# A change to a kernel

A Trainium2 kernel in raw Bass for eight cores. Each change is traced through the code before it is run; then its result is given, and at the end why.

## The inputs

From the reference program:

~~~python
kernel_name = 'mk_conv_preact_d1_conv_nchw96_1f175a'
_drawn_inputs = setup_inputs
def setup_inputs(seed: int = 0):
    np.random.seed(seed)
    _w = jnp.asarray
    def _rec_inputs():
        import jax
        import jax.numpy as jnp
        _gk = jax.random.key(seed)
        x = -0.0002221 + 1 * jax.random.normal(jax.random.fold_in(_gk, 1), (4, 96, 256, 256), jnp.float32)
        return x
    x = _rec_inputs()
    def _L0_conv_setup():
        import jax, jax.numpy as jnp
        import numpy as np
        from jax import lax
        DIM = 96
        HID = int(DIM * 2.0)
        C2 = HID * 2
        P = 8
        B, H, W = (4, 256, 256)
        def _dwconv(x, w):
            return lax.conv_general_dilated(x, w, window_strides=(1, 1), padding='SAME', feature_group_count=x.shape[1], dimension_numbers=('NCHW', 'OIHW', 'NCHW'))
        key = jax.random.key(seed)
        ks = jax.random.split(key, 7)
        x = jax.random.normal(ks[0], (B, DIM, H, W), dtype=jnp.float32)
        w_in = jax.random.normal(ks[1], (C2, DIM), dtype=jnp.float32) * (1.0 / np.sqrt(DIM))
        w_dw = jax.random.normal(ks[2], (C2, 1, 3, 3), dtype=jnp.float32) * (1.0 / 3.0)
        w_dw3 = jax.random.normal(ks[3], (HID, 1, 3, 3), dtype=jnp.float32) * (1.0 / 3.0)
        w_dw5 = jax.random.normal(ks[4], (HID, 1, 5, 5), dtype=jnp.float32) * (1.0 / 5.0)
        fft_filt = jnp.ones((C2, 1, 1, P, P // 2 + 1), dtype=jnp.float32)
        w_out = jax.random.normal(ks[5], (DIM, HID), dtype=jnp.float32) * (1.0 / np.sqrt(HID))
        return {'x': x, 'w_in': w_in, 'w_dw': w_dw, 'w_dw3': w_dw3, 'w_dw5': w_dw5, 'fft_filt': fft_filt, 'w_out': w_out}
    _L0_conv_all = _L0_conv_setup()
    _L0_conv_in = {k: v for k, v in _L0_conv_all.items() if k in ('w_in', 'w_dw', 'w_dw3', 'w_dw5', 'fft_filt', 'w_out', )}
    del _L0_conv_all
    return {
        "x": x,
        "L0_conv_w_in": _L0_conv_in["w_in"],
        "L0_conv_w_dw": _L0_conv_in["w_dw"],
        "L0_conv_w_dw3": _L0_conv_in["w_dw3"],
        "L0_conv_w_dw5": _L0_conv_in["w_dw5"],
        "L0_conv_fft_filt": _L0_conv_in["fft_filt"],
        "L0_conv_w_out": _L0_conv_in["w_out"],
    }
def setup_inputs(seed=0):
    import zlib
    import numpy as np
    out = dict(_drawn_inputs(seed))
    spreads = {'L0_conv_fft_filt': (1.0, 0.2)}
    factors = {}
    for name, (base, spread) in spreads.items():
        noise = np.random.default_rng([zlib.crc32(name.encode()), seed]).standard_normal(out[name].shape)
        drawn = base * np.exp(spread * noise) if base else spread * noise
        out[name] = jnp.asarray(drawn.astype(out[name].dtype))
    for name, factor in factors.items():
        out[name] = (out[name] * factor).astype(out[name].dtype)
    return out
~~~

## The kernel

This version passes the check below.

~~~python
from contextlib import ExitStack
import concourse.bass as bass
from concourse import mybir
F32 = mybir.dt.float32
F32R = mybir.dt.float32r
ALU = mybir.AluOpType
AF = mybir.ActivationFunctionType
B, DIM, H, W = 4, 96, 256, 256
NCORES = 2 * B
HID = 2 * DIM
C2 = 2 * HID
CT = C2 // 128
HALF = H // 2
P8 = 8
F64 = P8 * P8
NR = HALF // P8 + 1
NM = W // P8
NPATCH = NR * NM
NT = HALF // P8
NJ = W // 16 + 1
OFF = 3
TILES = NT * NJ
ABOVE = ((2, 1), (2, 0))
BESIDE = ((0, 3), (0, 4), (2, 1), (2, 0))
KFEAT = 112
NROW, NSIDE, NTOP = 14 * P8, 4 * P8, 48
SIDE = P8 + NSIDE
WIDE = 68
PIECE = 4
PIECES = (NROW + NSIDE + NTOP) // PIECE
CHUNK = 96
COLUMNS = tuple(range(0, NM, 2)) + tuple(range(1, NM, 2))
OWN = NM * NT
KEPT = TILES - NT
GROW = 128 * KEPT + NTOP * NM
EPS = 1e-5
def wait(eng, sem, value):
    if value > 0:
        eng.wait_ge(sem, value)
def dram(tensor, offset, dims):
    return bass.AP(tensor.tensor, offset, dims)
def view(ap, start, dims):
    return bass.AP(ap.tensor, ap.offset + start, [list(ap.ap[0])] + dims)
def stage_spectra(nc, io, keep):
    STEP = 1024
    NSTEP = (H - NR * P8) * W // STEP
    GP = 16
    GROUPS = NPATCH // 2 // GP
    UNIT = 8
    UNITS = NPATCH // 2 // UNIT
    X_RING, P_RING = 5, 4
    PART = NR * P8 / H
    with ExitStack() as ctx:
        sb = lambda name, shape, dt=F32: ctx.enter_context(nc.sbuf_tensor(name, shape, dt))
        sem = lambda name: ctx.enter_context(nc.semaphore(name))
        ps = ctx.enter_context(nc.psum_tensor("psA", [128, 8, 512], F32))
        U_RING = 3
        MEAN, VAR, BIAS, FEAT, FILT = 6, 7, 6, 6, 7
        xhat, w_parts = keep["xhat"], keep["w_parts"]
        xs = sb("xs", [DIM, X_RING, STEP])
        xp = sb("xp", [128, P_RING, GP, DIM])
        stats_rest = sb("stats_rest", [DIM, NSTEP * STEP // 512, 6])
        stats_wave = sb("stats_wave", [DIM, UNITS, 6])
        squares = sb("squares", [DIM, 2 * UNIT, F64 - 1])
        power_act = sb("power_act", [DIM, UNITS // 2])
        stats_zero = sb("stats_zero", [DIM, 2, 6])
        mv = sb("mv", [DIM, 3, 2])
        small = sb("small", [DIM, 14])
        part = sb("part", [DIM, 1])
        mean, power, var, dev, vin, ve, sd, r, step, scale, shift, spread, gap, var_p = (small[:, k:k + 1] for k in range(14))
        power_odd = sb("power_odd", [DIM, 1])[:]
        w_in = sb("w_in", [DIM, C2])
        w_scaled = sb("w_scaled", [DIM, C2])
        group = sb("group", [DIM, DIM])
        mix = sb("mix", [40, F64])
        filt = sb("filt", [40, C2])
        sel3, sel5 = sb("sel3", [81, KFEAT]), sb("sel5", [75, 3, KFEAT])
        q3 = sb("q3", [81, 2, HID])
        q5 = sb("q5", [75, 2, 3, HID])
        dft = sb("dft", [128, 128])
        dft_in = sem("dft_in")
        params = sem("params")
        x_in = [sem(f"x_in{k}") for k in range(X_RING)]
        xp_in = [sem(f"xp_in{k}") for k in range(P_RING)]
        x_used, zero_used = sem("x_used"), sem("zero_used")
        waves_used = [sem("waves_used_dve"), sem("waves_used_act")]
        products = sem("products")
        feat_ps, feat_sb = sem("feat_ps"), sem("feat_sb")
        spectra, kept = sem("spectra"), sem("kept")
        channel, g_mean, g_in, g_var = sem("channel"), sem("g_mean"), sem("g_in"), sem("g_var")
        var_eps, root, shifts, bias_ps = sem("var_eps"), sem("root"), sem("shifts"), sem("bias_ps")
        vchain = sem("vchain")
        block = ctx.enter_context(nc.Block())
        PARAMS = 11
        @block.sync
        def _(sp):
            def load_patches(g):
                wait(sp, spectra, (g - P_RING + 1) * (GP // UNIT))
                sp.dma_start(xp[:, g % P_RING], io["x_patches"][:, g * GP:(g + 1) * GP]).then_inc(xp_in[g % P_RING], 16)
            sp.dma_start(dft[:], io["dft"]).then_inc(dft_in, 16)
            for g in range(P_RING - 1):
                load_patches(g)
            for dst, src in ((q3[:, 0], io["q3a"]), (q3[:, 1], io["q3b"]), (q5[:, 0], io["q5a"]), (q5[:, 1], io["q5b"]),
                             (sel3[:], io["sel3"]), (sel5[:], io["sel5"]), (mix[:], io["mix"]), (filt[:], io["filt"]),
                             (w_in[:], io["w_in"]), (group[:], io["group"]),
                             (xhat[DIM:DIM + 1].rearrange("p f n -> p (f n)"), io["bias_row"])):
                sp.dma_start(dst, src).then_inc(params, 16)
            for g in range(P_RING - 1, GROUPS):
                load_patches(g)
        @block.vector
        def _(v):
            def chain(ins):
                chain.n += 1
                ins.then_inc(vchain, 1)
                v.wait_ge(vchain, chain.n)
            chain.n = 0
            def rest(n):
                v.wait_ge(x_in[n % X_RING], 16 * (n // X_RING + 1))
                for j in range(STEP // 512):
                    ins = v.bn_stats(stats_rest[:, n * (STEP // 512) + j, :], xs[:, n % X_RING, j * 512:(j + 1) * 512])
                ins.then_inc(x_used, 1)
            def waves(u):
                v.wait_ge(kept, u + 1)
                for h in range(2):
                    ins = v.bn_stats(stats_wave[:, u + h, :],
                                     ps[0:DIM, 2 * (u % U_RING) + h].rearrange("p (n f) -> p n f", f=F64)[:, :, 1:])
                ins.then_inc(waves_used[0], 1)
            def zero_frequency(h):
                v.wait_ge(kept, (h + 1) * UNITS // 2)
                v.bn_stats(stats_zero[:, h, :], xhat[0:DIM, 0, h * NPATCH // 2:(h + 1) * NPATCH // 2]).then_inc(zero_used, 1)
            v.memset(part[:], PART)
            for n in range(GROUPS):
                for u in range(n * GP // UNIT, (n + 1) * GP // UNIT):
                    if u % 2 == 0:
                        waves(u)
                    if u < NSTEP:
                        rest(u)
                    if u == NSTEP:
                        v.wait_ge(x_used, NSTEP)
                        v.bn_aggr(mv[:, 0], stats_rest[:].rearrange("p a b -> p (a b)"))
                    if u == UNITS // 2 + 1:
                        zero_frequency(0)
                if n == 2:
                    v.wait_ge(params, 16 * PARAMS)
                    v.tensor_tensor(q3[:, 0], q3[:, 0], q3[:, 1], ALU.mult).then_inc(products, 1)
                    v.tensor_tensor(q5[:, 0], q5[:, 0], q5[:, 1], ALU.mult).then_inc(products, 1)
            zero_frequency(1)
            v.wait_ge(waves_used[0], UNITS // 2)
            v.wait_ge(waves_used[1], UNITS // 2)
            v.bn_aggr(mv[:, 1], stats_wave[:].rearrange("p a b -> p (a b)"))
            v.tensor_reduce(power_odd, power_act[:], mybir.AxisListType.X, ALU.add)
            v.wait_ge(zero_used, 2)
            chain(v.bn_aggr(mv[:, 2], stats_zero[:].rearrange("p a b -> p (a b)")))
            (mean_rest, var_rest), (mean_wave, var_wave), (mean_zero, var_zero) = ((mv[:, k, 0:1], mv[:, k, 1:2]) for k in range(3))
            v.scalar_tensor_tensor(gap, mean_zero, 1 / P8, mean_rest, ALU.mult, ALU.subtract)
            v.scalar_tensor_tensor(power, mean_wave, mean_wave, var_wave, ALU.mult, ALU.add)
            chain(v.scalar_tensor_tensor(var_p, power_odd, (F64 - 1) / 2 / (UNITS // 2 * 2 * UNIT * (F64 - 1)), var_zero, ALU.mult, ALU.add))
            v.scalar_tensor_tensor(mean, gap, PART, mean_rest, ALU.mult, ALU.add).then_inc(channel, 1)
            v.scalar_tensor_tensor(spread, gap, gap, part[:], ALU.mult, ALU.mult)
            chain(v.scalar_tensor_tensor(var_p, power, (F64 - 1) / 2, var_p, ALU.mult, ALU.add))
            chain(v.tensor_scalar(spread, spread, var_rest, 1 - PART, ALU.add, ALU.mult))
            chain(v.scalar_tensor_tensor(var, var_p, PART / F64, spread, ALU.mult, ALU.add))
            v.wait_ge(channel, 1)
            v.wait_ge(g_mean, 1)
            chain(v.tensor_tensor(dev, mean, ps[0:DIM, MEAN, 0:1], ALU.subtract))
            v.scalar_tensor_tensor(vin, dev, dev, var, ALU.mult, ALU.add).then_inc(g_in, 1)
            v.wait_ge(g_var, 1)
            v.tensor_scalar(ve, ps[0:DIM, VAR, 0:1], EPS, None, ALU.add).then_inc(var_eps, 1)
            v.wait_ge(root, 1)
            chain(v.reciprocal(r, sd))
            v.wait_ge(var_eps, 1)
            chain(v.scalar_tensor_tensor(step, r, r, ve, ALU.mult, ALU.mult))
            chain(v.tensor_scalar(step, step, -0.5, 1.5, ALU.mult, ALU.add))
            chain(v.tensor_tensor(scale, r, step, ALU.mult))
            v.scalar_tensor_tensor(shift, ps[0:DIM, MEAN, 0:1], -float(P8), scale, ALU.mult, ALU.mult).then_inc(shifts, 1)
            chain(v.tensor_scalar(w_scaled[:], w_in[:], scale, None, ALU.mult))
            chain(v.tensor_copy(w_parts[0][0:DIM], w_scaled[:]))
            v.tensor_tensor(w_parts[1][0:DIM], w_scaled[:], w_parts[0][0:DIM].bitcast(F32), ALU.subtract)
            v.wait_ge(bias_ps, 1)
            chain(v.tensor_copy(w_parts[0][DIM:DIM + 1], ps[0:1, BIAS, 0:C2]))
            v.tensor_tensor(w_parts[1][DIM:DIM + 1], ps[0:1, BIAS, 0:C2], w_parts[0][DIM:DIM + 1].bitcast(F32), ALU.subtract)
        @block.gpsimd
        def _(pool):
            for n in range(NSTEP):
                wait(pool, x_used, n - X_RING + 1)
                pool.dma_start(xs[:, n % X_RING], io["x_rest"][:, n * STEP:(n + 1) * STEP]).then_inc(x_in[n % X_RING], 16)
        @block.tensor
        def _(pe):
            pe.wait_ge(dft_in, 16)
            for u in range(UNITS):
                g, at = divmod(u * UNIT, GP)
                if at == 0:
                    pe.wait_ge(xp_in[g % P_RING], 16 * (g // P_RING + 1))
                wait(pe, kept, u - U_RING + 1)
                wait(pe, waves_used[(u - U_RING) % 2], (u - U_RING) // 2 + 1)
                for n in range(UNIT):
                    ins = pe.matmul(ps[0:DIM, 2 * (u % U_RING) + n // 4, n % 4 * 128:(n % 4 + 1) * 128], xp[:, g % P_RING, at + n], dft[:],
                                    start=True, stop=True)
                ins.then_inc(spectra, 1)
                if u == 10:
                    pe.wait_ge(products, 2)
                    pe.matmul(ps[0:KFEAT, FEAT, 0:HID], sel3[:], q3[:, 0], start=True, stop=True)
                    for k in range(3):
                        pe.matmul(ps[0:KFEAT, FEAT, HID:2 * HID], sel5[:, k], q5[:, 0, k], start=(k == 0), stop=(k == 2))
                    for ct in range(CT):
                        ins = pe.matmul(ps[:, FILT, ct * F64:(ct + 1) * F64], filt[:, ct * 128:(ct + 1) * 128], mix[:], start=True, stop=True)
                    ins.then_inc(feat_ps, 1)
            pe.wait_ge(feat_sb, 1)
            pe.wait_ge(channel, 1)
            pe.matmul(ps[0:DIM, MEAN, 0:1], group[:], mean, start=True, stop=True).then_inc(g_mean, 1)
            pe.wait_ge(g_in, 1)
            pe.matmul(ps[0:DIM, VAR, 0:1], group[:], vin, start=True, stop=True).then_inc(g_var, 1)
            pe.wait_ge(shifts, 1)
            pe.matmul(ps[0:1, BIAS, 0:C2], shift, w_in[:], start=True, stop=True).then_inc(bias_ps, 1)
        @block.scalar
        def _(act):
            for u in range(UNITS):
                act.wait_ge(spectra, u + 1)
                first = 2 * (u % U_RING)
                act.copy(xhat[0:DIM, :, 2 * UNIT * u:2 * UNIT * (u + 1)],
                         ps[0:DIM, first:first + 2].rearrange("p b (n f) -> p f (b n)", f=F64)).then_inc(kept, 1)
                if u % 2:
                    wait(act, waves_used[1], u // 2)
                    act.activation(squares[:], view(ps[0:DIM, first], 1, [[F64, 2 * UNIT], [1, F64 - 1]]), AF.Square,
                                   accum_out=power_act[:, u // 2:u // 2 + 1]).then_inc(waves_used[1], 1)
                if u == 14:
                    act.wait_ge(feat_ps, 1)
                    act.copy(keep["feat"][:, :, 0], ps[0:KFEAT, FEAT, 0:HID])
                    act.copy(keep["feat"][:, :, 1], ps[0:KFEAT, FEAT, HID:2 * HID])
                    act.copy(keep["filt"][:].rearrange("p c f -> p (c f)"), ps[:, FILT, 0:CT * F64]).then_inc(feat_sb, 1)
            act.wait_ge(var_eps, 1)
            act.activation(sd, ve, AF.Sqrt).then_inc(root, 1)
def stage_mix(nc, keep, scratch):
    FQ = 2
    STEPS = F64 // FQ
    HALVES = NPATCH // 2
    X_RING, Y_RING = 4, 6
    AHEAD = 2
    UNITS = 4
    PASSES = ((0, 0), (1, 0), (0, 1))
    with ExitStack() as ctx:
        sb = lambda name, shape, dt=F32: ctx.enter_context(nc.sbuf_tensor(name, shape, dt))
        sem = lambda name: ctx.enter_context(nc.semaphore(name))
        ps = ctx.enter_context(nc.psum_tensor("psB", [128, 8, 512], F32))
        xhat, w_parts = keep["xhat"], keep["w_parts"]
        xt = [sb(f"xt{k}", [DIM + 1, X_RING, FQ, NPATCH], F32R) for k in ("_high", "_low")]
        y = sb("y", [128, Y_RING, FQ, NPATCH])
        high_set, low_set, mixed = sem("high_set"), sem("low_set"), sem("mixed")
        copied = [sem("copied_dve"), sem("copied_act")]
        stored = [sem(f"y_stored{k}") for k in range(Y_RING)]
        block = ctx.enter_context(nc.Block())
        def copy_unit(eng, scaled, n):
            slot = n // FQ % Y_RING
            wait(eng, stored[slot], all_stored(slot, n // FQ // Y_RING))
            eng.wait_ge(mixed, n + 1)
            bank = 2 * (n % UNITS)
            filt = keep["filt"][:, n // FQ % CT, n // (CT * FQ) * FQ + n % FQ:][:, 0:1]
            scaled(y[:, slot, n % FQ].rearrange("p (h n) -> p h n", h=2), ps[:, bank:bank + 2, 0:HALVES], filt).then_inc(copied[n % 2], 1)
        runs = [[(max(ct * 128, s * HID), min((ct + 1) * 128, (s + 1) * HID), s) for s in range(2)] for ct in range(CT)]
        runs = [[run for run in group if run[0] < run[1]] for group in runs]
        def all_stored(slot, times):
            return 16 * times * len(runs[slot % CT])
        @block.sync
        def _(sp):
            for n in range(STEPS * CT):
                step, ct = divmod(n, CT)
                for k in range(2):
                    sp.wait_ge(copied[k], n + 1)
                for first, last, s in runs[ct]:
                    sp.dma_start(dram(scratch["y"], (((first - s * HID) * F64 + step * FQ) * 2 + s) * NPATCH,
                                      [[F64 * 2 * NPATCH, last - first], [2 * NPATCH, FQ], [1, NPATCH]]),
                                 y[first - ct * 128:last - ct * 128, n % Y_RING]).then_inc(stored[n % Y_RING], 16)
            for k in range(Y_RING):
                sp.wait_ge(stored[k], all_stored(k, STEPS * CT // Y_RING))
        @block.scalar
        def _(act):
            def high(h):
                wait(act, mixed, (h - X_RING + 1) * CT * FQ)
                act.copy(xt[0][:, h % X_RING], xhat[:, h * FQ:(h + 1) * FQ]).then_inc(high_set, 1)
            for h in range(AHEAD):
                high(h)
            for h in range(STEPS):
                for ct in range(CT):
                    copy_unit(act, lambda out, p, filt: act.activation(out, p, AF.Copy, scale=filt), (h * CT + ct) * FQ + 1)
                    if ct == 0 and h + AHEAD < STEPS:
                        high(h + AHEAD)
        @block.vector
        def _(v):
            def low(h):
                v.wait_ge(high_set, h + 1)
                v.tensor_tensor(xt[1][:, h % X_RING], xhat[:, h * FQ:(h + 1) * FQ], xt[0][:, h % X_RING].bitcast(F32), ALU.subtract).then_inc(low_set, 1)
            for h in range(AHEAD):
                low(h)
            for h in range(STEPS):
                for ct in range(CT):
                    copy_unit(v, lambda out, p, filt: v.tensor_scalar(out, p, filt, None, ALU.mult), (h * CT + ct) * FQ)
                    if ct == 1 and h + AHEAD < STEPS:
                        low(h + AHEAD)
        @block.tensor
        def _(pe):
            for n in range(STEPS * CT * FQ):
                h, ct, f = n // (CT * FQ), n // FQ % CT, n % FQ
                pe.wait_ge(low_set, h + 1)
                wait(pe, copied[n % 2], (n - UNITS) // 2 + 1)
                for i, (wk, xk) in enumerate(PASSES):
                    for half in range(2):
                        ins = pe.matmul(ps[:, 2 * (n % UNITS) + half, 0:HALVES], w_parts[wk][:, ct * 128:(ct + 1) * 128],
                                        xt[xk][:, h % X_RING, f, half * HALVES:(half + 1) * HALVES], start=(i == 0), stop=(i == 2))
                ins.then_inc(mixed, 1)
def stage_conv(nc, io, keep, scratch):
    PASSES = ((0, 0), (1, 0), (0, 1))
    D_RING, H_RING, L_RING = 3, 3, 2
    AHEAD = 2
    SMALL_RING = 3
    B_RING = 4
    MAKE_RING = 4
    O_RING = 3
    G_RING = 3
    TOPS = 16
    ROW, LEAD = 24, 8
    MAT = (4 * ROW + LEAD) * P8
    with ExitStack() as ctx:
        sb = lambda name, shape, dt=F32: ctx.enter_context(nc.sbuf_tensor(name, shape, dt))
        sem = lambda name: ctx.enter_context(nc.semaphore(name))
        ps = ctx.enter_context(nc.psum_tensor("psC", [128, 8, 512], F32))
        OUT, TOP = (0, O_RING), (6, 7)
        d = sb("d", [128, D_RING, 2, NPATCH])
        y_high = sb("y_high", [128, H_RING, 2, OWN], F32R)
        y_low = sb("y_low", [128, L_RING, 2, OWN], F32R)
        d_top = sb("d_top", [128, SMALL_RING, 2, NM])
        m_row = sb("m_row", [128, 2 * CHUNK, NROW])
        m_side = sb("m_side", [128, 2 * CHUNK, NSIDE])
        m_tops = sb("m_top", [128, 2 * CHUNK + 1, NTOP])
        m_top = m_tops[:, 0:2 * CHUNK]
        side_pad = sb("side_pad", [128, 2, P8 + 4 * (WIDE - P8)])
        mat = [sb(f"mat{k}", [128, 2, MAT], F32R) for k in ("_high", "_low")]
        shared = sb("shared", [128, B_RING * PIECE * 128])
        basis = shared[0:KFEAT].rearrange("p (n c f) -> p n c f", c=PIECE, f=128)
        gt = shared[:, 0:G_RING * TILES].rearrange("p (n a) -> p n a", a=TILES)
        TOP_AT, SIDE_AT = G_RING * TILES, G_RING * TILES + TOPS * NM
        gt_top = shared[0:NTOP, TOP_AT:SIDE_AT].rearrange("p (t m) -> p t m", m=NM)
        d_side = shared[:, SIDE_AT:SIDE_AT + SMALL_RING * 4 * NT].rearrange("p (n s b r) -> p n s b r", s=2, b=2, r=NT)
        clear = sem("clear_c")
        d_in = [sem(f"d_in{k}") for k in range(D_RING)]
        basis_in = [sem(f"basis_in{k}") for k in range(B_RING)]
        made_ps, made = sem("made_ps"), [sem("made_dve"), sem("made_act")]
        high_set, low_set = sem("high_set_c"), sem("low_set_c")
        mat_high, mat_low = sem("mat_high"), sem("mat_low")
        side_in, small_in, top_done = sem("side_in"), sem("small_in"), sem("top_done")
        side_set = sem("side_set")
        prod = [sem("prod_x1"), sem("prod_x2")]
        gelu_set, gated = sem("gelu_set"), sem("gated")
        top_gelu, top_gated = sem("top_gelu"), sem("top_gated")
        g_out = [sem(f"g_out{k}") for k in range(G_RING)]
        top_out = sem("top_out")
        CLEARS = 4
        block = ctx.enter_context(nc.Block())
        def keep_piece(eng, copy, n):
            k = n % PIECES
            eng.wait_ge(made_ps, n + 1)
            for store, first, size in ((m_row, 0, NROW), (m_side, NROW, NSIDE), (m_top, NROW + NSIDE, NTOP)):
                if first <= k * PIECE < first + size:
                    own_at = k * PIECE - first
                    out = store[:, :, own_at:own_at + PIECE]
            copy(out, view(ps[:], n % MAKE_RING * 1024, [[1, 2 * CHUNK], [256, PIECE]])).then_inc(made[n % 2], 1)
        def own_patches(t):
            return view(d[:, t % D_RING], 0, [[NPATCH, 2], [NR, NM], [1, NT]])
        def split(y, slot):
            return y[:, slot].rearrange("p s (m r) -> p s m r", r=NT)
        def own_rows(p):
            at = 2 * p % CHUNK
            return m_row[:, 2 * at:2 * at + 4]
        def padded(m, p):
            return view(m[:, p % 2], LEAD * P8, [[ROW * P8, 4], [1, NROW]])
        @block.sync
        def _(sp):
            def load(t):
                wait(sp, low_set, t - D_RING + 1)
                wait(sp, small_in, t - D_RING + 1)
                for par in range(2):
                    sp.dma_start(d[par * F64:(par + 1) * F64, t % D_RING].rearrange("p s n -> p (s n)")[:, 0:2 * NPATCH - 1],
                                 dram(scratch["y"], t * F64 * 2 * NPATCH + par, [[2 * NPATCH, F64], [1, 2 * NPATCH - 1]])).then_inc(d_in[t % D_RING], 16)
            def store(t):
                sp.wait_ge(gated, t + 1)
                left = OFF * P8
                sp.dma_start(dram(scratch["g"], t * GROW, [[KEPT, left], [1, KEPT]]), gt[0:left, t % G_RING, 0:KEPT]).then_inc(g_out[t % G_RING], 16)
                sp.dma_start(dram(scratch["g"], t * GROW + left * KEPT, [[KEPT, 128 - left], [1, KEPT]]),
                             gt[left:128, t % G_RING, NT:TILES]).then_inc(g_out[t % G_RING], 16)
                if t % TOPS == TOPS - 1:
                    sp.wait_ge(top_gated, t // TOPS + 1)
                    sp.dma_start(dram(scratch["g"], (t - TOPS + 1) * GROW + 128 * KEPT, [[NM, NTOP], [GROW, TOPS], [1, NM]]),
                                  gt_top).then_inc(top_out, 16)
            def load_basis(n):
                if n % PIECES == 0:
                    for k in range(G_RING):
                        wait(sp, g_out[k], 32 * (n // PIECES * CHUNK // G_RING))
                    wait(sp, top_out, 16 * (n // PIECES * CHUNK // TOPS))
                wait(sp, made_ps, n - B_RING + 1)
                sp.dma_start(basis[:, n % B_RING], io["basis"][n % PIECES]).then_inc(basis_in[n % B_RING], 16)
            for n in range(B_RING):
                load_basis(n)
            for t in range(D_RING - 1):
                load(t)
            for n in range(B_RING, PIECES):
                load_basis(n)
            for t in range(HID):
                if t + D_RING - 1 < HID:
                    load(t + D_RING - 1)
                if t:
                    store(t - 1)
                if t and t % CHUNK == 0:
                    for k in range(PIECES):
                        load_basis(t // CHUNK * PIECES + k)
            store(HID - 1)
            for k in range(G_RING):
                sp.wait_ge(g_out[k], 32 * (HID // G_RING))
            sp.wait_ge(top_out, 16 * (HID // TOPS))
        @block.tensor
        def _(pe):
            def make(n):
                pe.wait_ge(basis_in[n % B_RING], 16 * (n // B_RING + 1))
                wait(pe, made[n % 2], (n - MAKE_RING) // 2 + 1)
                chunk = n // PIECES
                for c in range(PIECE):
                    ins = pe.matmul(view(ps[:], n % MAKE_RING * 1024 + c * 256, [[1, 2 * CHUNK]]), basis[:, n % B_RING, c],
                                    keep["feat"][:, chunk * CHUNK:(chunk + 1) * CHUNK].rearrange("p t s -> p (t s)"), start=True, stop=True)
                ins.then_inc(made_ps, 1)
            def tiles(t, s):
                ch = 2 * (t % 2) + s
                out = ps[:, OUT[s] + t % O_RING, 0:TILES]
                parts = (y_high[:, t % H_RING, s], y_low[:, t % L_RING, s])
                for q, j in enumerate((1, 1, 0)):
                    start = (ch * ROW + 8 * q) * P8
                    for i, (mk, yk) in enumerate(PASSES):
                        pe.matmul(out[:, j * NT:(j + NJ - 1) * NT], mat[mk][:, t // 2 % 2, start:start + 128],
                                  parts[yk][:, q % 2 * (NJ - 1) * NT:(q % 2 + 1) * (NJ - 1) * NT],
                                  start=(q == 0 and i == 0), stop=False, skip_group_check=True)
            def side(t, s):
                out = ps[:, OUT[s] + t % O_RING, 0:TILES]
                at = (2 * (t % 2) + s) * (WIDE - P8)
                pe.matmul(view(out[0:WIDE], 0, [[(NJ - 1) * NT, 2], [1, NT]]), side_pad[:, t // 2 % 2, at:at + WIDE],
                          d_side[:, t % SMALL_RING, s], start=False, stop=True, skip_group_check=True).then_inc(prod[s], 1)
            def top(t, s):
                at, slot = t % TOPS * NM, 2 * (t % CHUNK) + s
                return pe.matmul(ps[0:2 * NTOP, TOP[s], at:at + NM], m_tops[:, slot:slot + 2], d_top[:, t % SMALL_RING, s], start=True, stop=True)
            for t in range(HID):
                if t % CHUNK == 0:
                    wait(pe, gated, t)
                    wait(pe, top_gated, t // TOPS)
                    for k in range(PIECES):
                        make(t // CHUNK * PIECES + k)
                    pe.wait_ge(clear, CLEARS)
                pe.wait_ge(mat_low, t // 2 + 1)
                pe.wait_ge(low_set, t + 1)
                pe.wait_ge(small_in, t + 1)
                wait(pe, gelu_set, t - O_RING + 1)
                tiles(t, 0)
                wait(pe, gated, t - O_RING + 1)
                tiles(t, 1)
                pe.wait_ge(side_set, t // 2 + 1)
                side(t, 0)
                side(t, 1)
                wait(pe, top_gated, t // TOPS)
                top(t, 0)
                top(t, 1).then_inc(top_done, 1)
        @block.scalar
        def _(act):
            def high(t):
                act.wait_ge(d_in[t % D_RING], 32 * (t // D_RING + 1))
                wait(act, prod[1], t - H_RING + 1)
                act.copy(split(y_high, t % H_RING), own_patches(t)).then_inc(high_set, 1)
            def matrices(p):
                act.wait_ge(made[0], (2 * p // CHUNK + 1) * PIECES // 2)
                wait(act, prod[1], 2 * (p - 1))
                act.copy(padded(mat[0], p), own_rows(p)).then_inc(mat_high, 1)
            def gelu(t):
                act.wait_ge(prod[0], t + 1)
                wait(act, g_out[t % G_RING], 32 * (t // G_RING))
                act.activation(gt[:, t % G_RING], ps[:, OUT[0] + t % O_RING, 0:TILES], AF.Gelu).then_inc(gelu_set, 1)
                if t % TOPS == TOPS - 1:
                    act.wait_ge(top_done, t + 1)
                    wait(act, top_out, 16 * (t // TOPS))
                    act.activation(gt_top.rearrange("p t m -> p (t m)"), ps[0:NTOP, TOP[0]], AF.Gelu).then_inc(top_gelu, 1)
            act.wait_ge(clear, CLEARS)
            for t in range(AHEAD):
                high(t)
            for t in range(HID):
                if t % CHUNK == 0:
                    for k in range(1, PIECES, 2):
                        keep_piece(act, act.copy, t // CHUNK * PIECES + k)
                    matrices(t // 2)
                if t + AHEAD < HID:
                    high(t + AHEAD)
                if t % 2 == 0 and (t + 2) % CHUNK:
                    matrices(t // 2 + 1)
                gelu(t)
        @block.vector
        def _(v):
            def low(t):
                v.wait_ge(high_set, t + 1)
                wait(v, prod[1], t - L_RING + 1)
                v.tensor_tensor(split(y_low, t % L_RING), own_patches(t), split(y_high, t % H_RING).bitcast(F32), ALU.subtract).then_inc(low_set, 1)
            def matrices(p):
                v.wait_ge(mat_high, p + 1)
                v.tensor_tensor(padded(mat[1], p), own_rows(p), padded(mat[0], p).bitcast(F32), ALU.subtract).then_inc(mat_low, 1)
            def gate(t):
                v.wait_ge(prod[1], t + 1)
                v.wait_ge(gelu_set, t + 1)
                v.scalar_tensor_tensor(gt[:, t % G_RING], ps[:, OUT[1] + t % O_RING, 0:TILES], 0.0, gt[:, t % G_RING], ALU.max, ALU.mult).then_inc(gated, 1)
                if t % TOPS == TOPS - 1:
                    v.wait_ge(top_gelu, t // TOPS + 1)
                    v.scalar_tensor_tensor(gt_top.rearrange("p t m -> p (t m)"), ps[0:NTOP, TOP[1]], 0.0,
                                           gt_top.rearrange("p t m -> p (t m)"), ALU.max, ALU.mult).then_inc(top_gated, 1)
            for t in range(HID):
                if t % CHUNK == 0:
                    for k in range(0, PIECES, 2):
                        keep_piece(v, v.tensor_copy, t // CHUNK * PIECES + k)
                    low(t)
                    matrices(t // 2)
                    low(t + 1)
                if t % CHUNK + AHEAD < CHUNK:
                    low(t + AHEAD)
                if t % 2 == 0 and (t + 2) % CHUNK:
                    matrices(t // 2 + 1)
                gate(t)
        @block.gpsimd
        def _(pool):
            for k in range(2):
                pool.memset(mat[k][:].bitcast(F32), 0.0).then_inc(clear, 1)
            pool.memset(side_pad[:], 0.0).then_inc(clear, 1)
            pool.memset(m_tops[:, 2 * CHUNK], 0.0).then_inc(clear, 1)
            pool.wait_ge(clear, CLEARS)
            for t in range(HID):
                if t % CHUNK == 0:
                    pool.wait_ge(made[0], (t // CHUNK + 1) * PIECES // 2)
                    pool.wait_ge(made[1], (t // CHUNK + 1) * PIECES // 2)
                if t % 2 == 0:
                    wait(pool, prod[1], t - 2)
                    at = 2 * (t % CHUNK)
                    pool.tensor_copy(view(side_pad[:, t // 2 % 2], P8, [[WIDE - P8, 4], [1, NSIDE]]), m_side[:, at:at + 4]).then_inc(side_set, 1)
                pool.wait_ge(d_in[t % D_RING], 32 * (t // D_RING + 1))
                wait(pool, top_done, t - SMALL_RING + 1)
                own, k = d[:, t % D_RING], t % SMALL_RING
                pool.tensor_copy(d_side[:, k], view(own, 0, [[NPATCH, 2], [(NM - 1) * NR, 2], [1, NT]])).then_inc(side_in, 1)
                pool.wait_ge(side_in, t + 1)
                pool.tensor_copy(d_top[0:64, k], own[0:64, :, 0:NR * (NM - 1) + 1:NR])
                first = lambda m: NR * m - 1
                pool.tensor_copy(d_top[64:128, k, :, 0:NM // 2], own[64:128, :, first(NM // 2):first(NM):NR])
                pool.tensor_copy(d_top[64:128, k, :, NM // 2:NM - 1], own[64:128, :, first(1):first(NM // 2):NR])
                pool.tensor_copy(d_top[64:128, k, :, NM - 1:NM], own[0:64, :, 0:1]).then_inc(small_in, 1)
                pool.wait_ge(small_in, t + 1)
def stage_out(nc, io, keep, scratch):
    STEP = 1024
    RING, P_RING = 6, 4
    spans = [(at, min(STEP, GROW - at)) for at in range(0, GROW, STEP)]
    with ExitStack() as ctx:
        sb = lambda name, shape: ctx.enter_context(nc.sbuf_tensor(name, shape, F32))
        sem = lambda name: ctx.enter_context(nc.semaphore(name))
        ps = ctx.enter_context(nc.psum_tensor("psD", [128, P_RING, STEP], F32))
        w_out = sb("w_out", [DIM, 2, DIM])
        g = sb("g", [DIM, RING, 2, STEP])
        xr = sb("xr", [DIM, RING, STEP])
        w_out_in = sem("w_out_in")
        g_in = [sem(f"gd_in{k}") for k in range(RING)]
        x_in = [sem(f"xd_in{k}") for k in range(RING)]
        rectified, summed, added = sem("rectified"), sem("summed"), sem("added")
        out_st = [sem(f"out_st{k}") for k in range(RING)]
        block = ctx.enter_context(nc.Block())
        @block.sync
        def _(sp):
            sp.dma_start(w_out[:], io["w_out"]).then_inc(w_out_in, 16)
            for n, (at, size) in enumerate(spans):
                k = n % RING
                wait(sp, summed, n - RING + 1)
                sp.dma_start(g[:, k, :, 0:size], dram(scratch["g"], at, [[GROW, DIM], [DIM * GROW, 2], [1, size]])).then_inc(g_in[k], 16)
                wait(sp, out_st[k], 16 * (n // RING))
                sp.dma_start(xr[:, k, 0:size], io["x_tiles"][:, at:at + size]).then_inc(x_in[k], 16)
        @block.scalar
        def _(act):
            def rectify(n):
                act.wait_ge(g_in[n % RING], 16 * (n // RING + 1))
                part = g[:, n % RING, :, 0:spans[n][1]]
                act.activation(part, part, AF.Relu).then_inc(rectified, 1)
            rectify(0)
            for n, (at, size) in enumerate(spans):
                if n + 1 < len(spans):
                    rectify(n + 1)
                act.wait_ge(added, n + 1)
                act.dma_start(io["out"][:, at:at + size], xr[:, n % RING, 0:size]).then_inc(out_st[n % RING], 16)
            for k in range(RING):
                act.wait_ge(out_st[k], 16 * len(range(k, len(spans), RING)))
        @block.tensor
        def _(pe):
            pe.wait_ge(w_out_in, 16)
            for n, (at, size) in enumerate(spans):
                pe.wait_ge(rectified, n + 1)
                wait(pe, added, n - P_RING + 1)
                for c in range(0, size, 512):
                    for kt in range(2):
                        ins = pe.matmul(ps[0:DIM, n % P_RING, c:c + 512], w_out[:, kt], g[:, n % RING, kt, c:c + 512], start=(kt == 0), stop=(kt == 1))
                ins.then_inc(summed, 1)
        @block.vector
        def _(v):
            for n, (at, size) in enumerate(spans):
                v.wait_ge(summed, n + 1)
                v.wait_ge(x_in[n % RING], 16 * (n // RING + 1))
                part = xr[:, n % RING, 0:size]
                v.tensor_tensor(part, ps[0:DIM, n % P_RING, 0:size], part, ALU.add).then_inc(added, 1)
def build(nc, io):
    with ExitStack() as ctx:
        sb = lambda name, shape: ctx.enter_context(nc.sbuf_tensor(name, shape, F32))
        keep = {"feat": sb("feat", [KFEAT, HID, 2])}
        scratch = {
            "y": nc.dram_tensor("y_d", [HID, F64 * 2 * NPATCH], F32).ap(),
            "g": nc.dram_tensor("g_d", [HID, GROW], F32).ap(),
        }
        with ExitStack() as early:
            keep["filt"] = early.enter_context(nc.sbuf_tensor("filt_f", [128, CT, F64], F32))
            keep["xhat"] = early.enter_context(nc.sbuf_tensor("xhat", [DIM + 1, F64, NPATCH], F32))
            keep["w_parts"] = [early.enter_context(nc.sbuf_tensor(f"w{k}", [DIM + 1, C2], F32R)) for k in ("_high", "_low")]
            stage_spectra(nc, io, keep)
            stage_mix(nc, keep, scratch)
        stage_conv(nc, io, keep, scratch)
        stage_out(nc, io, keep, scratch)
def frequencies():
    import numpy as np
    i = np.arange(P8)
    done, rows, mix = set(), [], []
    for u in range(P8):
        for v in range(P8 // 2 + 1):
            twin = (-u % P8, -v % P8)
            if (u, v) in done:
                continue
            done |= {(u, v), twin}
            angle = 2 * np.pi * (u * i[:, None] + v * i[None, :]) / P8
            take = np.zeros((P8, P8 // 2 + 1))
            if v in (0, P8 // 2):
                take[u, v] += 0.5
                take[twin[0], v] += 0.5
            else:
                take[u, v] = 1
            waves = [np.cos(angle) / P8] if twin == (u, v) else [np.cos(angle) * 2 ** 0.5 / P8, np.sin(angle) * 2 ** 0.5 / P8]
            rows += waves
            mix += [take] * len(waves)
    return np.array(rows).reshape(F64, F64), np.array(mix).reshape(F64, 40)
def feature_sums():
    import numpy as np
    sums = []
    for n, low in ((3, 1), (5, 0)):
        sel = np.zeros((3, 3, n, n, KFEAT), np.float32)
        for a, b, x, z in np.ndindex(3, 3, n, n):
            row, a2, b2 = sel[a, b, x, z], x + low, z + low
            row[(a + a2) * 7 + b + b2] = 1
            if (a, a2) in ABOVE:
                row[49 + 7 * ABOVE.index((a, a2)) + b + b2] = 1
            if (b, b2) in BESIDE:
                row[63 + 7 * BESIDE.index((b, b2)) + a + a2] = 1
            if (a, a2) in ABOVE and (b, b2) in BESIDE:
                row[91 + 4 * ABOVE.index((a, a2)) + BESIDE.index((b, b2))] = 1
        sums.append(sel.reshape(-1, KFEAT))
    return sums
def feature_basis(waves):
    import numpy as np
    taps = np.zeros((KFEAT, NROW + NSIDE + NTOP, 2, P8, P8))
    beside = {(W - 1, W - 1): 0, (W - 2, W - 1): 1, (0, 0): 2, (1, 0): 3}
    def put(col, r, i, j, d, e, above=None, side=None):
        if 0 <= d < 7 and 0 <= e < 7:
            taps[d * 7 + e, col, r, i, j] += 1
            if above is not None:
                taps[49 + 7 * above + e, col, r, i, j] -= 1
            if side is not None:
                taps[63 + 7 * side + d, col, r, i, j] -= 1
            if above is not None and side is not None:
                taps[91 + 4 * above + side, col, r, i, j] += 1
    for r, i, j in np.ndindex(2, P8, P8):
        for p in range(P8):
            for n in range(14):
                put((13 - n) * P8 + p, r, i, j, P8 * r + i - p, j - n + 6)
            for k, side in enumerate((3, 2, 0, 1)):
                if j == (0 if side > 1 else P8 - 1) and 0 <= P8 * r + i - p < 7:
                    taps[63 + 7 * side + P8 * r + i - p, NROW + k * P8 + p, r, i, j] -= 1
        for p in range(OFF):
            above = p if i == 0 and p < 2 else None
            for c in range(P8):
                put(NROW + NSIDE + p * P8 + c, r, i, j, i - p + OFF, P8 * r + j - c, above)
                out, at = (W - 5 + c, W - P8 + j) if c < 5 else (c - 5, j)
                if (c < 5) == (r == 0):
                    put(NROW + NSIDE + 24 + p * P8 + c, r, i, j, i - p + OFF, at - out + OFF, above, beside.get((out, at)))
    by_wave = np.einsum("kcrx,fx->kcrf", taps.reshape(KFEAT, -1, 2, F64), waves)
    return by_wave.reshape(KFEAT, PIECES, PIECE, 128).transpose(1, 0, 2, 3)
def constants():
    import numpy as np
    waves, take = frequencies()
    sum3, sum5 = feature_sums()
    values = {
        "group": np.kron(np.eye(DIM // 3), np.full((3, 3), 1 / 3)),
        "dft": np.kron(np.eye(2), waves.T),
        "mix": take.T,
        "sel3": sum3,
        "sel5": sum5.reshape(3, 75, KFEAT).transpose(1, 0, 2),
        "basis": feature_basis(waves),
        "bias_row": np.concatenate([np.ones((1, NPATCH)), np.zeros((1, (F64 - 1) * NPATCH))], 1),
    }
    return {k: np.ascontiguousarray(v, dtype=np.float32) for k, v in values.items()}
def tile_order(img):
    import numpy as np
    left = 16 - OFF
    wide = np.concatenate([img[:, :, W - left:], img, img[:, :, :OFF]], 2)
    tiles = wide[:, OFF:OFF + HALF].reshape(DIM, NT, P8, NJ, 16)[..., ::-1].transpose(0, 4, 2, 3, 1)
    tiles = np.concatenate([tiles[:, :OFF, :, :-1], tiles[:, OFF:, :, 1:]], 1).reshape(DIM, -1)
    right = wide[:, :OFF, 16:].reshape(DIM, OFF, NM, P8).transpose(0, 1, 3, 2)[..., COLUMNS].reshape(DIM, -1)
    corner = np.concatenate([img[:, :, W - 5:], img[:, :, :OFF]], 2)
    corner = np.repeat(corner[:, :OFF].reshape(DIM, OFF * P8, 1), NM, 2).reshape(DIM, -1)
    return np.ascontiguousarray(np.concatenate([tiles, right, corner], 1))
def image_order(out):
    import numpy as np
    kept = out[:, :128 * KEPT].reshape(DIM, 16, P8, NJ - 1, NT)
    tiles = np.zeros((DIM, 16, P8, NJ, NT), out.dtype)
    tiles[:, :OFF, :, :-1], tiles[:, OFF:, :, 1:] = kept[:, :OFF], kept[:, OFF:]
    tiles = tiles[:, ::-1].transpose(0, 4, 2, 3, 1).reshape(DIM, HALF, NJ * 16)[:, :, 16 - OFF:W + 16 - OFF]
    top = out[:, 128 * KEPT:].reshape(DIM, 2, OFF, P8, NM)
    rows = top[:, 0][..., np.argsort(COLUMNS)].transpose(0, 1, 3, 2).reshape(DIM, OFF, W)
    rows = np.concatenate([rows[:, :, :W - P8], top[:, 1, :, :, NM - 1]], 2)
    rows = np.concatenate([rows[:, :, W - OFF:], rows[:, :, :W - OFF]], 2)
    return np.concatenate([rows, tiles[:, :HALF - OFF]], 1)
def core_arrays(core, x, w_in, w_dw, w_dw3, w_dw5, filt, w_out):
    import numpy as np
    img, lower = x[core // 2], core % 2
    if lower:
        img, w_dw, w_dw3, w_dw5 = (a[..., ::-1, :] for a in (img, w_dw, w_dw3, w_dw5))
        filt = filt[..., -np.arange(P8) % P8, :]
    patches = img[:, :NR * P8].reshape(DIM, NR, P8, NM, P8).transpose(3, 1, 2, 4, 0)[list(COLUMNS)]
    dw = w_dw.reshape(2, HID, 9).transpose(0, 2, 1)
    dw3, dw5 = w_dw3.reshape(HID, 9).T, w_dw5.reshape(HID, 25).T
    q5 = lambda a: a.reshape(3, 75, HID).transpose(1, 0, 2)
    arrays = {
        "x_rest": img[:, NR * P8:].reshape(DIM, -1),
        "x_patches": patches.reshape(NPATCH // 2, 128, DIM).transpose(1, 0, 2),
        "x_tiles": tile_order(img),
        "w_in": w_in.T,
        "w_out": w_out.T.reshape(2, DIM, DIM).transpose(1, 0, 2),
        "filt": filt.reshape(C2, 40).T,
        "q3a": np.repeat(dw[0], 9, 0), "q3b": np.concatenate([dw3] * 9),
        "q5a": q5(np.repeat(dw[1], 25, 0)), "q5b": q5(np.concatenate([dw5] * 9)),
    }
    return {k: np.ascontiguousarray(v) for k, v in arrays.items()}
def kernel(x, L0_conv_w_in, L0_conv_w_dw, L0_conv_w_dw3, L0_conv_w_dw5, L0_conv_fft_filt, L0_conv_w_out):
    import numpy as np
    from concourse.bass_utils import run_bass_kernel_spmd
    weights = [np.asarray(a) for a in (L0_conv_w_in, L0_conv_w_dw, L0_conv_w_dw3, L0_conv_w_dw5, L0_conv_fft_filt, L0_conv_w_out)]
    x = np.asarray(x)
    fixed = constants()
    maps = [{f"in_{k}": v for k, v in {**core_arrays(core, x, *weights), **fixed}.items()} for core in range(NCORES)]
    nc = bass.Bass("TRN2", target_bir_lowering=False)
    io = {k[3:]: nc.dram_tensor(k, v.shape, F32, kind="ExternalInput").ap() for k, v in maps[0].items()}
    io["out"] = nc.dram_tensor("out_0", (DIM, GROW), F32, kind="ExternalOutput").ap()
    build(nc, io)
    res = run_bass_kernel_spmd(nc, maps, core_ids=list(range(NCORES)))
    out = np.empty((B, DIM, H, W), np.float32)
    for core in range(NCORES):
        rows = image_order(res.results[core]["out_0"])
        if core % 2:
            out[core // 2, :, HALF:] = rows[:, ::-1]
        else:
            out[core // 2, :, :HALF] = rows
    return out
~~~

## The check

Each version is built for the chip and then run in the instruction-level simulator with its race detector on. The run must end, and the outputs must be finite and agree with the reference within bounds. A version can fail by a data race, a semaphore race, a deadlock, NaN or inf, wrong values, a read of memory that it has not written, or a refusal by the build. The simulator fills memory that was never written with NaN and refuses most reads of bytes that still belong to an earlier tile.

## Change 1, to the kernel above

~~~diff
--- before.py
+++ after.py
@@ -399,18 +399,19 @@
                 sp.dma_start(basis[:, n % B_RING], io["basis"][n % PIECES]).then_inc(basis_in[n % B_RING], 16)
             for n in range(B_RING):
                 load_basis(n)
-            for t in range(D_RING - 1):
+            for t in range(D_RING):
                 load(t)
             for n in range(B_RING, PIECES):
                 load_basis(n)
             for t in range(HID):
-                if t + D_RING - 1 < HID:
-                    load(t + D_RING - 1)
+                if t % CHUNK and t + D_RING < HID:
+                    load(t + D_RING)
                 if t:
                     store(t - 1)
-                if t and t % CHUNK == 0:
-                    for k in range(PIECES):
+                if t % CHUNK == 0:
+                    for k in range(PIECES if t else 0):
                         load_basis(t // CHUNK * PIECES + k)
+                    load(t + D_RING)
             store(HID - 1)
             for k in range(G_RING):
                 sp.wait_ge(g_out[k], 32 * (HID // G_RING))
~~~

### Trace

1. Hunk by hunk.
 - Pre-loop: `for t in range(D_RING)` issues load(0), load(1) and load(2) instead of two loads, into `d` slots 0, 1, 2, with 32 counts each on `d_in[0..2]`.
 - Loop head: off chunk boundaries, trip t issues load(t+3) instead of load(t+2), guarded by `t + D_RING < HID`.
 - Boundary: at t = 0 and t = 96, load(t+3) comes after store and after the basis loads. `range(PIECES if t else 0)` keeps t = 0 free of basis loads.
 - No buffer, shape or PSUM bank changes.

2. Is every channel loaded exactly once, in order? Pre-loop gives 0, 1, 2. Trip 0 gives 3 and trips 1..95 give 4..98. Trip 96 gives 99, and trips 97..188 give 100..191. Trips 189..191 fail the guard. The boundary load has no guard but only reaches 3 and 99. That makes 192 loads, 64 per slot. `d_in` ends at 64*32 per slot, which matches `32 * (t // D_RING + 1)` at t = 191.

3. Can an earlier load overwrite a live slot? load(u) waits `low_set` >= u-2 and `small_in` >= u-2. load(3) overwrites slot 0 and needs low(0) and small(0). low(0) waits `high_set` 1, so the ScalarE read of the slot is finished too. GpSimd's copies of channel 0 end with the one that increments `small_in`. That copy follows the others in each Q7 core's order, and the instruction completes only when all cores do, as the Trainium skill states. PE never reads `d`; it reads `y_high`, `y_low`, `d_side` and `d_top`. The `gated` wait in front of load(u) falls from u-3 to u-4, but neither value covers GpSimd's copies of channel u-3, and the `low_set` and `small_in` waits cover all of that channel's readers, so no protection is lost there.

4. Can a `d_in` wait be met by the wrong increments? The two DMAs of a load share a semaphore, and waits ask for the full 32 of each round. load(t+3) issues only after high(t) and the GpSimd trip t passed their waits, proved through `low_set` t+1 and `small_in` t+1. A partial count of the next round cannot meet an old wait.

5. Start-up: does SP stall? load(2) has non-positive thresholds and runs at once. Basis loads 4..47 depend only on `made_ps`. PE makes all 48 pieces with `keep_piece` on the two engines; beyond the basis they need from SP only load(0) and load(1), already issued, which ScalarE's high(0) and high(1) wait for ahead of its pieces. Trip 0 then waits for low(0), which VectorE does after its 24 pieces, and for small(0), after `made` 24 and 24 and d_in[0]. Both arrive. Trip 1, load(4): low(1) needs high(1), which is pre-loop on ScalarE, and prod[1] >= 0. It passes, then store(0) waits `gated` 1. gelu(0) follows high(2), whose load is already issued.

6. Middle trip, t = 50: load(53) stands before store(49) and needs low(50) and small(50). low(50) is in VectorE trip 48, after gate(47); gelu(47) needs store(44). small(50) needs `top_done` 48 and prod[1] 48, hence channel 47 on PE, including `top_gated` 2 from gate(31). None waits for store(49). ScalarE's high(52), ahead of gelu(50), has load(52) from trip 49. No cycle.

7. Chunk boundary. Trip 95: load(98) needs `low_set` 96 and `small_in` 96. low(95) was in VectorE trip 93; small(95) needs d_in for 95, loaded in trip 92. Trip 96 skips the head, runs store(95), then basis 48..95, then load(99), needing `low_set` 97. low(96) is only issued in VectorE trip 96 after its pieces, which need the basis: the loads precede this wait, so it resolves. small(96) waits `made` 48 and 48, likewise available. high(98), after ScalarE's pieces, uses load(98) from trip 95. high(99) is in ScalarE trip 97.

8. Does the basis overwrite live bytes of `shared`? d_side occupies 1328..1519, inside basis slot 2 (1024..1535). GpSimd's writes for channel 95 are ordered by load(98)'s `small_in` 96, now in trip 95, still ahead of the basis. PE's reads are ordered by store(95)'s `gated` 96, which follows prod[1] 96. The gt stores are covered by `g_out` 32*32 and `top_out` 96, both issued by then. GpSimd trip 96 writes d_side only after all pieces are made.

9. Tail: the last loads finish at trip 188; stores 188..191 and the final waits (g_out 2048, top_out 192) keep their counts.

10. Weighing: coverage, slot reuse and progress all close. The riskiest new access is load(99) at the boundary, closed by standing after `load_basis(t // CHUNK * PIECES + k)` and by the `low_set` and `small_in` waits. The forecast is a pass.

Verdict before the run: it passes the check (chance of passing: 95 in 100).

### Result

The version passed the check. It also gave the right result on a Trainium2 chip.

## Why change 1 passed

A near version deadlocked:

~~~text
DeadlockException: Deadlock detected!
simulate(): machine quiescent with 5 timeline(s) still parked — deadlock:
  Core 0: SP waits for DVE, DVE waits for PE, PE waits for SP.
  Core 0: SP is stuck at I-4188 (EventSemaphore, just before kernel.py:381): low_set_c (Sem152) is 96 and must be >= 97. DVE I-13441 (TensorTensor, kernel.py:502) would add 1, but comes 50 instructions after I-13391, where DVE is stuck; 95 more instructions would add to it.
[cut]
~~~

From that version to this one:

~~~diff
--- before.py
+++ after.py
@@ -405,11 +405,12 @@
                 load_basis(n)
             for t in range(HID):
-                if t + D_RING < HID:
+                if t % CHUNK and t + D_RING < HID:
                     load(t + D_RING)
                 if t:
                     store(t - 1)
-                if t and t % CHUNK == 0:
-                    for k in range(PIECES):
+                if t % CHUNK == 0:
+                    for k in range(PIECES if t else 0):
                         load_basis(t // CHUNK * PIECES + k)
+                    load(t + D_RING)
             store(HID - 1)
             for k in range(G_RING):
~~~

The riskiest place is trip 96. The next 48 basis pieces pass through SP, and `load(99)` waits for `low_set` 97. That count comes from `low(96)`, which VectorE issues only after its 24 `keep_piece` copies. Each copy waits `made_ps`, and PE's `make` waits `basis_in`, which SP must feed. Here the head is `if t % CHUNK and t + D_RING < HID`, so trip 96 skips it, issues basis 48..95, and only then calls `load(t + D_RING)`.

The near version kept `if t + D_RING < HID: load(t + D_RING)` at the head of every trip. Its message shows SP stuck with `low_set_c` at 96 and needing 97, and the ring SP, DVE, PE, SP. Only `low` adds to `low_set`, so with the count at 96 the next add, I-13441, is `low(96)`. It comes 50 instructions after the parked I-13391, which fits the wait of the first piece copy: 24 copies with a wait each make 48 instructions, and `low(96)` has two waits of its own. Those are exactly the lines that differ.

The kernel before change 1 loaded only two ahead. Its trip 96 called `load(98)`, which needs `low_set` 96, and `low(95)` is issued in VectorE trip 93.

The deciding rule comes from the code and the message: a queue stops at its first unmet wait, so what the producer needs must be issued ahead of it.

The trace in hindsight. Step 7 decided it: `load(99)` needs `low_set` 97, and the basis loads precede that wait. The near version's message prints the same threshold.

Step 3 is false for one load: the `gated` wait "falls from u-3 to u-4". For u = 99 it stays 96, which is u-3, since `store(95)` precedes `load(99)` both before and after the change. The conclusion survives, because `low_set` and `small_in` protect the slot.

The recounted numbers hold: 192 loads, 2048 per `d_in`, `d_side` at 1328..1519, `g_out` 1024 and `top_out` 96 at the boundary. The pass bears out step 8's answer about `shared` in the simulator; the chip's right result is separate evidence.

To carry over. When a prefetch on an in-order queue is moved one trip further ahead, check at each chunk boundary whether its slot-free wait now needs work that depends on loads issued later on the same queue.
